# A change to a kernel

A Trainium2 kernel in Tile. Each change is traced through the code before it is run; then its result is given, and at the end why.

## The reference

~~~python
import numpy as np
import jax
import jax.numpy as jnp
def _softmax(x, axis=-1):
    return jax.nn.softmax(x, axis=axis)
def _gelu(x):
    return jax.nn.gelu(x, approximate=True)
def _silu(x):
    return jax.nn.silu(x)
def _sigmoid(x):
    return jax.nn.sigmoid(x)
def _layernorm(x, axis=-1, eps=1e-05):
    m = jnp.mean(x, axis=axis, keepdims=True)
    v = jnp.var(x, axis=axis, keepdims=True)
    return (x - m) / jnp.sqrt(v + eps)
def _scatter_add(tgt, idx, src, axis=0):
    return tgt.at[idx].add(src)
def _segment_sum(src, seg, n):
    return jax.ops.segment_sum(src, seg, n)
kernel_name = 'mk_seq_postln_d1_jaxref_r4_b56138'
def setup_inputs(seed: int=0):
    np.random.seed(seed)
    _w = jnp.asarray
    def _L0_attn_setup():
        import jax, jax.numpy as jnp
        import numpy as np
        import math
        D_MODEL = 512
        NUM_HEADS = 16
        HEAD_DIM = D_MODEL // NUM_HEADS
        key = jax.random.key(seed)
        k_x, k_wqkv, k_bqkv, k_wo, k_bo = jax.random.split(key, 5)
        B, S = (2, 512)
        scale = 1.0 / math.sqrt(D_MODEL)
        return {'x': jax.random.normal(k_x, (B, S, D_MODEL), dtype=jnp.float32), 'w_qkv': jax.random.normal(k_wqkv, (3 * D_MODEL, D_MODEL), dtype=jnp.float32) * scale, 'b_qkv': jax.random.normal(k_bqkv, (3 * D_MODEL,), dtype=jnp.float32) * 0.01, 'w_out': jax.random.normal(k_wo, (D_MODEL, D_MODEL), dtype=jnp.float32) * scale, 'b_out': jax.random.normal(k_bo, (D_MODEL,), dtype=jnp.float32) * 0.01}
    _L0_attn_in = _L0_attn_setup()
    def _L0_ffn_setup():
        import jax, jax.numpy as jnp
        import numpy as np
        ZERO_POINT = 128.0
        def _dequant(wq, scale):
            return (wq.astype(jnp.float32) - ZERO_POINT) * scale[:, None]
        key = jax.random.key(seed)
        ks = jax.random.split(key, 7)
        H, I = (512, 2048)
        B, S = (2, 512)
        hidden_state = jax.random.normal(ks[0], (B, S, H), dtype=jnp.float32)
        gate_w = jax.random.randint(ks[1], (I, H), 0, 64, dtype=jnp.int32)
        up_w = jax.random.randint(ks[2], (I, H), 0, 64, dtype=jnp.int32)
        down_w = jax.random.randint(ks[3], (H, I), 0, 64, dtype=jnp.int32)
        gate_scale = jax.random.uniform(ks[4], (I,), dtype=jnp.float32) * 0.02
        up_scale = jax.random.uniform(ks[5], (I,), dtype=jnp.float32) * 0.02
        down_scale = jax.random.uniform(ks[6], (H,), dtype=jnp.float32) * 0.02
        return {'hidden_state': hidden_state, 'gate_w': gate_w, 'gate_scale': gate_scale, 'up_w': up_w, 'up_scale': up_scale, 'down_w': down_w, 'down_scale': down_scale}
    _L0_ffn_in = _L0_ffn_setup()
    _d = {'L0_attn_x': _L0_attn_in['x'], 'L0_attn_w_qkv': _L0_attn_in['w_qkv'], 'L0_attn_b_qkv': _L0_attn_in['b_qkv'], 'L0_attn_w_out': _L0_attn_in['w_out'], 'L0_attn_b_out': _L0_attn_in['b_out'], 'L0_ffn_gate_w': _L0_ffn_in['gate_w'], 'L0_ffn_gate_scale': _L0_ffn_in['gate_scale'], 'L0_ffn_up_w': _L0_ffn_in['up_w'], 'L0_ffn_up_scale': _L0_ffn_in['up_scale'], 'L0_ffn_down_w': _L0_ffn_in['down_w'], 'L0_ffn_down_scale': _L0_ffn_in['down_scale']}
    _x0 = _d['L0_attn_x']
    _d['L0_attn_x'] = jax.random.normal(jax.random.fold_in(jax.random.key(seed), 1), (4, 512, 512), dtype=_x0.dtype)
    del _x0
    return _d
def reference(L0_attn_x, L0_attn_w_qkv, L0_attn_b_qkv, L0_attn_w_out, L0_attn_b_out, L0_ffn_gate_w, L0_ffn_gate_scale, L0_ffn_up_w, L0_ffn_up_scale, L0_ffn_down_w, L0_ffn_down_scale):
    def _L0_attn_ref(x, w_qkv, b_qkv, w_out, b_out):
        import jax, jax.numpy as jnp
        import numpy as np
        import math
        D_MODEL = 512
        NUM_HEADS = 16
        HEAD_DIM = D_MODEL // NUM_HEADS
        B, S, D = x.shape
        H, Hd = (NUM_HEADS, HEAD_DIM)
        qkv = jnp.einsum('bsd,ed->bse', x, w_qkv) + b_qkv
        qkv = qkv.reshape(B, S, 3, H, Hd)
        q = jnp.transpose(qkv[:, :, 0], (0, 2, 1, 3))
        k = jnp.transpose(qkv[:, :, 1], (0, 2, 1, 3))
        v = jnp.transpose(qkv[:, :, 2], (0, 2, 1, 3))
        scores = jnp.einsum('bhqd,bhkd->bhqk', q, k) / math.sqrt(Hd)
        causal = jnp.triu(jnp.full((S, S), -jnp.inf, dtype=scores.dtype), k=1)
        scores = scores + causal[None, None]
        attn = jax.nn.softmax(scores, axis=-1)
        out = jnp.einsum('bhqk,bhkd->bhqd', attn, v)
        out = jnp.transpose(out, (0, 2, 1, 3)).reshape(B, S, D)
        return jnp.einsum('bsd,ed->bse', out, w_out) + b_out
    def _L0_ffn_ref(hidden_state, gate_w, gate_scale, up_w, up_scale, down_w, down_scale):
        import jax, jax.numpy as jnp
        import numpy as np
        ZERO_POINT = 128.0
        def _dequant(wq, scale):
            return (wq.astype(jnp.float32) - ZERO_POINT) * scale[:, None]
        Wg = _dequant(gate_w, gate_scale)
        Wu = _dequant(up_w, up_scale)
        Wd = _dequant(down_w, down_scale)
        g = jnp.einsum('bsh,ih->bsi', hidden_state, Wg)
        u = jnp.einsum('bsh,ih->bsi', hidden_state, Wu)
        h = jax.nn.silu(g) * u
        return jnp.einsum('bsi,hi->bsh', h, Wd)
    x = L0_attn_x
    x = _layernorm(x + _L0_attn_ref(x, L0_attn_w_qkv, L0_attn_b_qkv, L0_attn_w_out, L0_attn_b_out), axis=-1)
    x = _layernorm(x + _L0_ffn_ref(x, L0_ffn_gate_w, L0_ffn_gate_scale, L0_ffn_up_w, L0_ffn_up_scale, L0_ffn_down_w, L0_ffn_down_scale), axis=-1)
    return x
_drawn_inputs = setup_inputs
def setup_inputs(seed=0):
    import zlib
    import numpy as np
    out = dict(_drawn_inputs(seed))
    spreads = {}
    factors = {}
    for name, (base, spread) in spreads.items():
        noise = np.random.default_rng([zlib.crc32(name.encode()), seed]).standard_normal(out[name].shape)
        drawn = base * np.exp(spread * noise) if base else spread * noise
        out[name] = jnp.asarray(drawn.astype(out[name].dtype))
    for name, factor in factors.items():
        out[name] = (out[name] * factor).astype(out[name].dtype)
    return out
~~~

## The kernel

This version passes the check below. Lines that stand in the diff are not repeated here, as marked.

~~~python
import math
from contextlib import ExitStack
import concourse.bass as bass
import concourse.tile as tile
from concourse import mybir
from concourse.bass import ts
from concourse.masks import make_identity
from concourse._compat import with_exitstack
F32 = mybir.dt.float32
F32R = mybir.dt.float32r
I32 = mybir.dt.int32
AF = mybir.ActivationFunctionType
ALU = mybir.AluOpType
AX = mybir.AxisListType
PSUM = bass.MemoryType.PSUM
EPS = 1e-5
# ... lines 17 to 29 stand in the diff
    b_out: bass.AP,
    gate_wT: bass.AP,
    gate_s: bass.AP,
    up_wT: bass.AP,
    up_s: bass.AP,
    down_wT: bass.AP,
    down_s: bass.AP,
    out: bass.AP,
):
    nc = tc.nc
    P = 128
    B, D, S = xT.shape
    FF = gate_wT.shape[1]
    HD = 32
    NDC = D // P
# ... lines 45 to 121 stand in the diff
            out=sel[96:100], in_=sel[96:100], compare_op=ALU.not_equal, fill=1.0, base=-r,
            pattern=[[-1, 2], [0, S]], channel_multiplier=1,
# ... lines 124 to 454 stand in the diff
    from concourse.bass_utils import run_bass_kernel_spmd
    a = {k: np.asarray(v) for k, v in inputs.items()}
# ... lines 457 to 469 stand in the diff
        "gate_s": a["L0_ffn_gate_scale"].reshape(FF // 128, 128).T,
        "up_wT": a["L0_ffn_up_w"].T,
        "up_s": a["L0_ffn_up_scale"].reshape(FF // 128, 128).T,
        "down_wT": a["L0_ffn_down_w"].T,
        "down_s": a["L0_ffn_down_scale"].reshape(1, D),
    }
    nc = bacc.Bacc("TRN2", target_bir_lowering=False, num_devices=1)
    arrays, args = {}, []
    for name, v in laid.items():
        v = np.ascontiguousarray(v)
        arrays[f"in_{name}_dram"] = v
        args.append(
            nc.dram_tensor(
                f"in_{name}_dram", v.shape, mybir.dt.from_np(v.dtype), kind="ExternalInput"
# ... lines 484 to 490 stand in the diff
~~~

## The check

Each version is built for the chip and then run in the instruction-level simulator with its race detector on. The run must end, and the outputs must be finite and agree with the reference within bounds. A version can fail by a data race, a semaphore race, a deadlock, NaN or inf, wrong values, a read of memory that it has not written, or a refusal by the build. The simulator fills memory that was never written with NaN and refuses most reads of bytes that still belong to an earlier tile. Tile gives a tile its slot at its first write; tiles of one tag take their slots in the order in which the code first writes them, while other ready work may be reordered; a deadlock over slots is found when the kernel is built.

## Change 1, to the kernel above

~~~diff
--- before.py
+++ after.py
@@ -17,13 +17,25 @@
 ZERO_POINT = 128.0
 MASKED = -3.0e38
 HI, LO = 0, 1
+NBA, NBF = 5, 3
+NKT = 2
+TLS = True
+NU = 71
+GROUP = 4
+PREFETCH = 6
+BACKLOG = 12.0
+CONV = 2
+SLOT = "Q T0 | V S0 S1 a3 | e T1 | S2 | T2 A0 | S3 A1 | T3 M | A2"
+PHI = ("act", "act", "act", "act")
+PLO = ("pool", "pool", "pool", "pool")
 @with_exitstack
 def tile_attention_ffn_postln(
     ctx: ExitStack,
     tc: tile.TileContext,
     x: bass.AP,
     xT: bass.AP,
-    w_qkvT: bass.AP,
+    w_qkT: bass.AP,
+    w_vT: bass.AP,
     b_qk: bass.AP,
     b_v: bass.AP,
     w_outT: bass.AP,
@@ -45,77 +57,115 @@
     NFC = FF // P
     NT = S // P
     NP = D // (2 * HD)
+    NPAIR = B * NP
     QSCALE = 1.0 / math.sqrt(HD)
+    HALF = P // 2
+    DR = bass.MemoryType.DRAM
     const = ctx.enter_context(tc.tile_pool(name="const", bufs=1))
     small = ctx.enter_context(tc.tile_pool(name="small", bufs=4))
-    ps2 = ctx.enter_context(tc.tile_pool(name="ps2", bufs=2, space=PSUM))
-    ps1 = ctx.enter_context(tc.tile_pool(name="ps1", bufs=4, space=PSUM))
-    dram = ctx.enter_context(tc.tile_pool(name="dram", bufs=1, space=bass.MemoryType.DRAM))
-    def bank(name):
-        return ps1.tile([P, S], F32, tag="b1", name=name)
-    def banks2(name):
-        return ps2.tile([P, 2, S], F32, tag="b2", name=name)
+    work = ctx.enter_context(tc.tile_pool(name="work", bufs=2))
+    ps = ctx.enter_context(tc.tile_pool(name="ps", bufs=1, space=PSUM))
+    dram = ctx.enter_context(tc.tile_pool(name="dram", bufs=1, space=DR))
+    def bank(name, fill=False):
+        return ps.tile([P, S], F32, tag="f" if fill else "a", name=name, bufs=NBF if fill else NBA)
+    def u(name, dt=F32R):
+        return work.tile([P, S], dt, tag="u", name=name, bufs=NU)
     ident = const.tile([P, P], F32, name="ident")
     make_identity(nc, ident)
     ident_r = const.tile([P, P], F32R, name="ident_r")
     nc.vector.tensor_copy(ident_r, ident)
-    mask = const.tile([P, 2, P], F32, name="mask")
+    mask = const.tile([P, S], F32, name="mask")
     nc.gpsimd.memset(mask, 0.0)
     nc.gpsimd.affine_select(
-        out=mask, in_=mask, compare_op=ALU.is_ge, fill=MASKED, base=0,
-        pattern=[[0, 2], [-1, P]], channel_multiplier=1,
+        out=mask[:, S - P :], in_=mask[:, S - P :], compare_op=ALU.is_ge, fill=MASKED, base=0,
+        pattern=[[-1, P]], channel_multiplier=1,
     )
-    eps = const.tile([P, NT], F32, name="eps")
+    eps = const.tile([P, 1], F32, name="eps")
     nc.gpsimd.memset(eps, EPS)
-    neghalf = const.tile([P, NT], F32, name="neghalf")
+    neghalf = const.tile([P, 1], F32, name="neghalf")
     nc.gpsimd.memset(neghalf, -0.5)
-    def wtile(pool, name, **kw):
-        return pool.tile([P, 4, D], F32R, tag="w", name=name, **kw)
-    def u4(name):
-        return const.tile([P, 2, S], F32R, tag="u4", name=name, bufs=17)
-    def stage(name, dt=F32):
-        return const.tile([P, S], dt, tag="stage", name=name, bufs=4)
-    def split(hi, lo, src, hi_eng="pool", lo_eng="pool"):
-        if hi_eng == "pool":
-            nc.gpsimd.tensor_scalar(hi, src, 1.0, 1.0, ALU.mult, ALU.mult)
-        elif hi_eng == "dve":
-            nc.vector.tensor_copy(hi, src)
-        else:
-            nc.scalar.copy(hi, src)
-        if lo_eng == "pool":
-            nc.gpsimd.tensor_tensor(lo, src, hi.bitcast(F32), ALU.subtract)
-        else:
-            nc.vector.tensor_tensor(lo, src, hi.bitcast(F32), ALU.subtract)
-    p1 = tc.tile_pool(name="p1", bufs=2)
-    w1 = p1.__enter__()
-    q_dram = dram.tile([B, NDC, 2, P, S], F32, name="q_dram")
-    k_dram = dram.tile([B, NDC, 2, P, S], F32, name="k_dram")
+    q_dram = dram.tile([B, NDC, 3 * P, S], F32, name="q_dram")
+    k_dram = dram.tile([B, NDC, 3 * P, S], F32, name="k_dram")
+    v_dram = dram.tile([B, NT * 2, P, D], F32, name="v_dram")
+    w_dram = dram.tile([3 * NFC, P, S], F32, name="w_dram")
     x1_dram = dram.tile([B * S, D], F32, name="x1_dram")
     bqk_sb = const.tile([P, 2 * NDC], F32, name="bqk_sb")
-    bv_sb = const.tile([HD, D // HD], F32, name="bv_sb")
-    bo_sb = w1.tile([P, D], F32, name="bo_sb", bufs=1)
-    wqkv = {}
-    def load_w(t, c, src, tiles):
-        s = stage(f"ws_{t}_{c}")
+    bv_sb = const.tile([P, D], F32, name="bv_sb")
+    bo_sb = const.tile([P, D], F32, name="bo_sb")
+    ds_sb = const.tile([P, D], F32, name="ds_sb")
+    gs_sb = const.tile([P, NFC], F32, name="gs_sb")
+    us_sb = const.tile([P, NFC], F32, name="us_sb")
+    gh_sb = const.tile([P, NFC], F32, name="gh_sb")
+    gu_sb = const.tile([P, NFC], F32, name="gu_sb")
+    def to_hi(eng, hi, src):
+        if eng == "pool":
+            nc.gpsimd.tensor_scalar(hi, src, 1.0, 1.0, ALU.mult, ALU.mult)
+        elif eng == "dve":
+            nc.vector.tensor_copy(hi, src)
+        else:
+            nc.scalar.copy(hi, src)
+    def to_lo(eng, lo, src, hi):
+        e = nc.gpsimd if eng == "pool" else nc.vector
+        e.tensor_tensor(lo, src, hi.bitcast(F32), ALU.subtract)
+    def split(name, src, hi_eng, lo_eng):
+        hi, lo = u(f"{name}_hi"), u(f"{name}_lo")
+        to_hi(hi_eng, hi, src)
+        to_lo(lo_eng, lo, src, hi)
+        return hi, lo
+    PAIRS = ((HI, HI), (HI, LO), (LO, HI))
+    ws, xs = {}, {}
+    def load_w(t, c, src, engs):
+        s = u(f"ws_{t}_{c}", F32)
         nc.sync.dma_start(s, src)
-        split(tiles[HI][:, c, :], tiles[LO][:, c, :], s, "dve", "dve" if t == 0 else "pool")
-    def weights(t):
-        tiles = [wtile(const, f"wqkv{t}_{h}", bufs=6) for h in (HI, LO)]
-        wqkv[t] = tiles
-        return tiles
-    xs = {}
-    def load_x(b, c, engs=("pool", "pool")):
-        s = stage(f"xs_{b}_{c}")
+        ws[t, c] = split(f"w_{t}_{c}", s, *engs)
+    def load_x(b, c, engs):
+        s = u(f"xs_{b}_{c}", F32)
         nc.sync.dma_start(s, xT[b, ts(c, P), :])
-        t = u4(f"xT_{b}_{c}")
-        split(t[:, HI, :], t[:, LO, :], s, *engs)
-        xs[b, c] = t
-    NKT = 3
-    k_tiles = []
+        xs[b, c] = split(f"x_{b}_{c}", s, *engs)
+    def qk_unit(b, t, hg):
+        a = bank(f"qk_{b}_{t}_{hg}", True)
+        n = 0
+        for c in range(NDC):
+            for hw, hx in PAIRS:
+                nc.tensor.matmul(
+                    a, ws[t, c][hw][:, ts(hg, P)], xs[b, c][hx],
+                    start=(n == 0), stop=(n == 3 * NDC - 1),
+                )
+                n += 1
+        hi, lo = u(f"qkh_{b}_{t}_{hg}"), u(f"qkl_{b}_{t}_{hg}")
+        bias = bqk_sb[:, t * NDC + hg : t * NDC + hg + 1]
+        nc.scalar.activation(hi, a, AF.Identity, bias=bias)
+        nc.vector.scalar_tensor_tensor(lo, a, bias, hi.bitcast(F32), ALU.add, ALU.subtract)
+        dst = (q_dram, k_dram)[t][b, hg].rearrange("(i p) s -> p i s", p=P)
+        twice = hi.bitcast(F32).unsqueeze(1).to_broadcast([P, 2, S])
+        if t == 0:
+            nc.sync.dma_start(dst[:, 0::2, :], twice)
+            nc.sync.dma_start(dst[:, 1, :], lo.bitcast(F32))
+        else:
+            nc.sync.dma_start(dst[:, 0:2, :], twice)
+            nc.sync.dma_start(dst[:, 2, :], lo.bitcast(F32))
+    def v_unit(b, tt):
+        a = bank(f"v_{b}_{tt}", True)
+        n = 0
+        for c in range(NDC):
+            for hx, hw in PAIRS:
+                nc.tensor.matmul(
+                    a, xs[b, c][hx][:, ts(tt, P)], ws[2, c][hw],
+                    start=(n == 0), stop=(n == 3 * NDC - 1),
+                )
+                n += 1
+        v = u(f"v_{b}_{tt}", F32)
+        nc.vector.tensor_tensor(v, a, bv_sb, ALU.add)
+        for l, part in enumerate(split(f"v_{b}_{tt}", v, "act", "pool")):
+            nc.sync.dma_start(v_dram[b, 2 * tt + l], part.bitcast(F32))
+    k_tiles, v_tiles = [], []
     for i in range(NKT):
-        kt = w1.tile([P, 2, S], F32R, name=f"kstack{i}", bufs=1)
-        k_tiles.append(kt)
-    sel = w1.tile([P, 2, S], F32, tag="p", name="sel")
+        k_tiles.append(const.tile([P, 2, S], F32R, name=f"kstack{i}"))
+    for i in range(2):
+        vt = const.tile([P, 2, 2 * NT, HALF], F32R, name=f"vpair{i}")
+        nc.gpsimd.memset(vt.bitcast(F32), 0.0)
+        v_tiles.append(vt)
+    sel = work.tile([P, 2, S], F32, tag="p", name="sel")
     nc.gpsimd.memset(sel[96:100], 0.0)
     for r in (0, 2):
         nc.gpsimd.affine_select(
@@ -124,331 +174,365 @@
         )
     for kt in k_tiles:
         nc.gpsimd.tensor_scalar(kt[96:100], sel[96:100], 1.0, 1.0, ALU.mult, ALU.mult)
-    MM_US = 0.216
-    def qk_unit(b, t, hg):
-        ps = bank(f"qk_{b}_{t}_{hg}")
-        n = 0
-        for c in range(NDC):
-            for hw, hx in ((HI, HI), (HI, LO), (LO, HI)):
-                nc.tensor.matmul(
-                    ps, wqkv[t][hw][:, c, ts(hg, P)], xs[b, c][:, hx, :],
-                    start=(n == 0), stop=(n == 3 * NDC - 1),
-                )
-                n += 1
-        st = u4(f"qks_{b}_{t}_{hg}")
-        bias = bqk_sb[:, t * NDC + hg : t * NDC + hg + 1]
-        nc.scalar.activation(st[:, HI, :], ps, AF.Identity, bias=bias)
-        nc.vector.scalar_tensor_tensor(
-            st[:, LO, :], ps, bias, st[:, HI, :].bitcast(F32), ALU.add, ALU.subtract
+    spread_f = const.tile([8, 4, HD], F32, name="spread_f")
+    nc.gpsimd.memset(spread_f, 0.0)
+    for r in (0, 4):
+        nc.gpsimd.affine_select(
+            out=spread_f, in_=spread_f, compare_op=ALU.not_equal, fill=1.0, base=-r,
+            pattern=[[-1, 4], [0, HD]], channel_multiplier=1,
         )
-        dst = (q_dram, k_dram)[t][b, hg]
-        nc.sync.dma_start(dst.rearrange("l p s -> p l s"), st.bitcast(F32))
-    vs = {}
-    def v_unit(b, tt):
-        ps = bank(f"v_{b}_{tt}")
-        n = 0
-        for c in range(NDC):
-            for hx, hw in ((HI, HI), (HI, LO), (LO, HI)):
-                nc.tensor.matmul(
-                    ps, xs[b, c][:, hx, ts(tt, P)], wqkv[2][hw][:, c, :],
-                    start=(n == 0), stop=(n == 3 * NDC - 1),
-                )
-                n += 1
-        v = u4(f"v_{b}_{tt}").rearrange("p l s -> p (l s)").rearrange(
-            "p (h l d) -> p h l d", l=2, d=HD
-        )
-        ps3 = ps.rearrange("p (h d) -> p h d", d=HD)
-        nc.scalar.copy(v[:, :, HI, :], ps3)
-        nc.vector.tensor_tensor(v[:, :, LO, :], ps3, v[:, :, HI, :].bitcast(F32), ALU.subtract)
-        vs[b, tt] = v
-    qst, kst = {}, {}
+    spread = const.tile([8, 4, HD], F32R, name="spread")
+    nc.gpsimd.tensor_scalar(spread, spread_f, 1.0, 1.0, ALU.mult, ALU.mult)
+    qst, kst, vst = {}, {}, {}
     def load_qk(t):
         b, hp = divmod(t, NP)
-        hg, r0 = hp // 2, (hp % 2) * 2 * HD
-        q = w1.tile([P, 2, S], F32R, tag="qstack", name=f"qst_{t}", bufs=2)
+        hg, r0 = hp // 2, (hp % 2) * 2
+        q = work.tile([P, 2, S], F32R, tag="qstack", name=f"qst_{t}", bufs=NKT)
         k = k_tiles[t % NKT]
-        for dst, src, parts in ((q, q_dram, (HI, LO, HI)), (k, k_dram, (HI, HI, LO))):
-            for i, h in enumerate(parts):
-                nc.sync.dma_start(
-                    dst[i * HD : (i + 1) * HD].bitcast(F32),
-                    src[b, hg, h, r0 : r0 + 2 * HD, :].rearrange("(j d) s -> d j s", j=2),
-                )
+        for dst, src in ((q, q_dram), (k, k_dram)):
+            nc.sync.dma_start(
+                dst[0:96].bitcast(F32),
+                src[b, hg].rearrange("(r h) s -> r h s", h=4)[:, r0 : r0 + 2, :],
+            )
         qst[t], kst[t] = q, k
-    nmax, tot = {}, {}
+    def load_v(t):
+        b, hp = divmod(t, NP)
+        v = v_tiles[t % 2]
+        for j in range(2):
+            h = 2 * hp + j
+            nc.sync.dma_start(
+                v[:, j].bitcast(F32)[:, :, j * HD : (j + 1) * HD],
+                v_dram[b, :, :, h * HD : (h + 1) * HD].rearrange("c p d -> p c d"),
+            )
+        vst[t] = v
+    mx, tot, rt = {}, {}, {}
     def s_unit(t, qt):
         n = (qt + 1) * P
         if qt == 0:
-            nmax[t] = small.tile([P, NT, 2], F32, tag="nmax", name=f"nmax_{t}")
+            mx[t] = small.tile([P, NT, 2], F32, tag="mx", name=f"mx_{t}")
             tot[t] = small.tile([P, NT, 2], F32, tag="tot", name=f"tot_{t}")
         if qt < 2:
-            sc = bank(f"sc_{t}_{qt}")[:, : 2 * n].rearrange("p (j n) -> p j n", j=2)
-        else:
-            sc = banks2(f"sc_{t}_{qt}")[:, :, :n]
+            a = bank(f"sc_{t}_{qt}")
+            sc = [a[:, j * n : (j + 1) * n] for j in range(2)]
+        else:
+            sc = [bank(f"sc_{t}_{qt}_{j}")[:, :n] for j in range(2)]
         for j in range(2):
             nc.tensor.matmul(
-                sc[:, j, :], qst[t][0:96, j, ts(qt, P)], kst[t][0:96, j, :n],
-                start=True, stop=True,
-            )
-        nc.vector.tensor_tensor(sc[:, :, ts(qt, P)], sc[:, :, ts(qt, P)], mask, ALU.add)
-        nm = nmax[t][:, qt, :]
-        nc.vector.tensor_reduce(nm, sc, AX.X, ALU.max, negate=True)
+                sc[j], qst[t][0:96, j, ts(qt, P)], kst[t][0:96, j, :n], start=True, stop=True
+            )
+        for j in range(2):
+            nc.vector.tensor_tensor_reduce(
+                sc[j], sc[j], mask[:, S - n :], 1.0, MASKED, ALU.add, ALU.max,
+                mx[t][:, qt, j : j + 1],
+            )
         nms = small.tile([P, 2], F32, tag="nms", name=f"nms_{t}_{qt}")
-        nc.vector.tensor_scalar(nms, nm, QSCALE, None, ALU.mult)
+        nc.vector.tensor_scalar(nms, mx[t][:, qt, :], -QSCALE, None, ALU.mult)
         for j in range(2):
             nc.scalar.activation(
-                sc[:, j, :], sc[:, j, :], AF.Exp, bias=nms[:, j : j + 1], scale=QSCALE,
+                sc[j], sc[j], AF.Exp, bias=nms[:, j : j + 1], scale=QSCALE,
                 accum_out=tot[t][:, qt, j : j + 1],
             )
-    def lse_unit(t):
-        ln = small.tile([P, NT, 2], F32, tag="ln", name=f"ln_{t}")
-        nc.scalar.activation(ln, tot[t], AF.Ln)
-        a = small.tile([P, NT, 2], F32, tag="lse", name=f"lse_{t}")
-        nc.vector.scalar_tensor_tensor(a, ln, -1.0 / QSCALE, nmax[t], ALU.mult, ALU.add)
-        ahl = small.tile([P, NT, 2, 2], F32R, tag="lsehl", name=f"lsehl_{t}")
-        nc.vector.tensor_copy(ahl[:, :, HI, :], a)
-        nc.vector.tensor_tensor(ahl[:, :, LO, :], a, ahl[:, :, HI, :].bitcast(F32), ALU.subtract)
-        ps = bank(f"lset_{t}")
+    def rows(name, hl, k):
+        a = bank(name)
         for qt in range(NT):
-            nc.tensor.transpose(
-                ps[0:4, ts(qt, P)].bitcast(F32R),
-                ahl[:, qt, :, :].rearrange("p l j -> p (l j)"), ident_r,
-            )
-        for j in range(2):
-            nc.scalar.copy(qst[t][96:100, j, :], ps[0:4, :])
-    pT = {}
+            nc.tensor.transpose(a[0:k, ts(qt, P)].bitcast(F32R), hl[:, qt], ident_r)
+        return a
+    def max_unit(t):
+        hl = small.tile([P, NT, 2, 2], F32R, tag="mhl", name=f"mhl_{t}")
+        nc.vector.tensor_scalar(hl[:, :, HI, :], mx[t], -1.0, None, ALU.mult)
+        nc.vector.scalar_tensor_tensor(
+            hl[:, :, LO, :], mx[t], -1.0, hl[:, :, HI, :].bitcast(F32), ALU.mult, ALU.subtract
+        )
+        a = rows(f"mrow_{t}", hl.rearrange("p t l j -> p t (l j)"), 4)
+        for j in range(2):
+            nc.scalar.copy(qst[t][96:100, j, :], a[0:4, :])
+    pT, avs = {}, {}
     def st_unit(t, kc):
         n = S - kc * P
         if kc >= 2:
-            st = bank(f"st_{t}_{kc}")[:, : 2 * n].rearrange("p (j n) -> p j n", j=2)
-        else:
-            st = banks2(f"st_{t}_{kc}")[:, :, :n]
+            a = bank(f"st_{t}_{kc}")
+            st = [a[:, j * n : (j + 1) * n] for j in range(2)]
+        else:
+            st = [bank(f"st_{t}_{kc}_{j}")[:, :n] for j in range(2)]
+        p = work.tile([P, 2, S], F32, tag="p", name=f"p_{t}_{kc}")[:, :, :n]
         for j in range(2):
             nc.tensor.matmul(
-                st[:, j, :], kst[t][0:100, j, ts(kc, P)], qst[t][0:100, j, kc * P :],
+                st[j], kst[t][0:100, j, ts(kc, P)], qst[t][0:100, j, kc * P :],
                 start=True, stop=True,
             )
-        p = w1.tile([P, 2, S], F32, tag="p", name=f"p_{t}_{kc}")[:, :, :n]
-        nc.scalar.activation(p, st, AF.Exp, scale=QSCALE)
+        if kc >= 2:
+            nc.scalar.activation(
+                p, a[:, : 2 * n].rearrange("p (j n) -> p j n", j=2), AF.Exp, scale=QSCALE
+            )
+        else:
+            for j in range(2):
+                nc.scalar.activation(p[:, j, :], st[j], AF.Exp, scale=QSCALE)
         nc.gpsimd.affine_select(
             out=p[:, :, :P], in_=p[:, :, :P], compare_op=ALU.is_ge, fill=0.0, base=0,
             pattern=[[0, 2], [1, P]], channel_multiplier=-1,
         )
-        hl = w1.tile([P, 2, 2, n], F32R, tag=f"pT{kc}", name=f"pT_{t}_{kc}", bufs=1)
-        split(hl[:, HI], hl[:, LO], p, "dve", "pool")
+        hl = work.tile([P, 2, 2, n], F32R, tag=f"pT{kc}", name=f"pT_{t}_{kc}", bufs=1)
+        to_hi(PHI[kc], hl[:, HI], p)
+        to_lo(PLO[kc], hl[:, LO], p, hl[:, HI])
         pT[t, kc] = hl
-    oT = {}
-    oT_f = {}
-    def av_unit(t, j):
-        b, hp = divmod(t, NP)
-        h = 2 * hp + j
-        hg = h // 4
-        av = bank(f"av_{t}_{j}")
-        n = 0
-        for kc in range(NT):
+    def av_unit(t, kc):
+        if kc == 0:
+            avs[t] = bank(f"av_{t}")
+        hl = pT.pop((t, kc))
+        for j in range(2):
             for l in (HI, LO):
                 nc.tensor.matmul(
-                    av[0:64, kc * P :],
-                    vs[b, kc][:, h, :, :].rearrange("p l d -> p (l d)"),
-                    pT[t, kc][:, l, j, :],
-                    start=(n == 0), stop=(n == 2 * NT - 1),
+                    avs[t][:, kc * P :], vst[t][:, j, 2 * kc : 2 * kc + 2, :].rearrange("p l d -> p (l d)"), hl[:, l, j, :],
+                    start=(kc == j == l == 0), stop=(kc == NT - 1 and j == l == 1),
                 )
-                n += 1
-        low = w1.tile([HD, S], F32, tag="vlow", name=f"vlow_{t}_{j}")
-        nc.scalar.copy(low, av[HD : 2 * HD, :])
-        if h % 4 == 0:
-            oT_f[b, hg] = w1.tile([P, S], F32, tag="oTf", name=f"oTf_{b}_{hg}")
+    oT, oT_f = {}, {}
+    def end_unit(t):
+        b, hp = divmod(t, NP)
+        hg, odd = hp // 2, hp % 2
+        a = avs.pop(t)
+        low = u(f"vlow_{t}", F32)
+        nc.scalar.copy(low[0:HALF], a[HALF:P, :])
+        if not odd:
+            oT_f[b, hg] = u(f"oTf_{b}_{hg}", F32)
+            rt[b, hg] = small.tile([P, NT, 4], F32, tag="rt", name=f"rt_{b}_{hg}")
         o = oT_f[b, hg]
-        r = (h % 4) * HD
-        nc.vector.scalar_tensor_tensor(
-            o[r : r + HD, :], av[0:HD, :], bv_sb[:, h : h + 1], low, ALU.add, ALU.add
+        nc.vector.tensor_tensor(
+            o[odd * HALF : (odd + 1) * HALF], a[0:HALF, :], low[0:HALF], ALU.add
         )
-        if h % 4 == 3:
-            t4 = u4(f"oT_{b}_{hg}")
-            split(t4[:, HI, :], t4[:, LO, :], o)
-            oT[b, hg] = t4
+        r = rt[b, hg]
+        nc.vector.reciprocal(r[:, :, 2 * odd : 2 * odd + 2], tot[t])
+        if odd:
+            hl = small.tile([P, NT, 2, 4], F32R, tag="rhl", name=f"rhl_{b}_{hg}")
+            nc.vector.tensor_copy(hl[:, :, HI, :], r)
+            nc.vector.tensor_tensor(
+                hl[:, :, LO, :], r, hl[:, :, HI, :].bitcast(F32), ALU.subtract
+            )
+            a = rows(f"rrow_{t}", hl.rearrange("p t l j -> p t (l j)"), 8)
+            r8 = u(f"r8_{t}")
+            nc.scalar.copy(r8[0:8], a[0:8, :])
+            nc.tensor.matmul(
+                a, spread.rearrange("r h d -> r (h d)"), r8[0:8], start=True, stop=True
+            )
+            nc.vector.tensor_tensor(o, a, o, ALU.mult)
+            oT[b, hg] = split(f"oT_{b}_{hg}", o, "pool", "pool")
     def layernorm(tag, dst, src):
         st = small.tile([P, 6], F32, tag="st", name=f"st_{tag}")
         nc.vector.bn_stats(st, src)
         mv = small.tile([P, 2], F32, tag="mv", name=f"mv_{tag}")
         nc.vector.bn_aggr(mv, st)
         var = small.tile([P, 1], F32, tag="var", name=f"var_{tag}")
-        nc.gpsimd.tensor_tensor(var, mv[:, 1:2], eps[:, 0:1], ALU.add)
+        nc.gpsimd.tensor_tensor(var, mv[:, 1:2], eps, ALU.add)
         rstd = small.tile([P, 1], F32, tag="rstd", name=f"rstd_{tag}")
-        nc.gpsimd.tensor_tensor(rstd, var, neghalf[:, 0:1], ALU.pow)
+        nc.gpsimd.tensor_tensor(rstd, var, neghalf, ALU.pow)
         nc.vector.tensor_scalar(dst, src, mv[:, 0:1], rstd, ALU.subtract, ALU.mult)
+    X1 = {}
     def out_unit(b, tt):
-        xt = w1.tile([P, D], F32, tag="xres", name=f"xres_{b}_{tt}")
-        nc.sync.dma_start(xt, x[ts(b * NT + tt, P), :])
-        nc.gpsimd.tensor_tensor(xt, xt, bo_sb, ALU.add)
-        ps = bank(f"op_{b}_{tt}")
+        t = u(f"xres_{b}_{tt}", F32)
+        nc.sync.dma_start(t, x[ts(b * NT + tt, P), :])
+        nc.gpsimd.tensor_tensor(t, t, bo_sb, ALU.add)
+        a = bank(f"op_{b}_{tt}", True)
         n = 0
         for c in range(NDC):
-            for ho, hw in ((HI, HI), (HI, LO), (LO, HI)):
+            for ho, hw in PAIRS:
                 nc.tensor.matmul(
-                    ps, oT[b, c][:, ho, ts(tt, P)], wo[hw][:, c, :],
+                    a, oT[b, c][ho][:, ts(tt, P)], ws[3, c][hw],
                     start=(n == 0), stop=(n == 3 * NDC - 1),
                 )
                 n += 1
-        nc.vector.tensor_tensor(xt, ps, xt, ALU.add)
-        layernorm(f"a{b}_{tt}", xt, xt)
-        nc.sync.dma_start(x1_dram[ts(b * NT + tt, P), :], xt)
-    tiles = weights(0)
+        nc.vector.tensor_tensor(t, a, t, ALU.add)
+        layernorm(f"a{b}_{tt}", t, t)
+        nc.sync.dma_start(x1_dram[ts(b * NT + tt, P), :], t)
+        X1[b, tt] = t
+    def w_source(i):
+        kind, fc = divmod(i, NFC)
+        if kind == 2:
+            return down_wT[ts(fc, P), :]
+        return (gate_wT, up_wT)[kind][:, ts(fc, P)].rearrange("(c p) n -> p c n", p=P)
+    def convert_w(i):
+        s = u(f"wi_{i}", I32)
+        src = w_source(i)
+        nc.sync.dma_start(s if i >= 2 * NFC else s.rearrange("p (c n) -> p c n", n=P), src)
+        w = u(f"wc_{i}")
+        if i % 2:
+            nc.vector.tensor_scalar(w, s, -ZERO_POINT, None, ALU.add)
+        else:
+            nc.gpsimd.tensor_scalar(w, s, -ZERO_POINT, 1.0, ALU.add, ALU.mult)
+        nc.sync.dma_start(w_dram[i], w.bitcast(F32))
+    NG = NFC // GROUP
+    w_order = []
+    for g in range(NG):
+        for fc in range(g * GROUP, (g + 1) * GROUP):
+            w_order += [fc, NFC + fc]
+        w_order += [2 * NFC + fc for fc in range(g * GROUP, (g + 1) * GROUP)]
+    w_stream = [(b, i) for b in range(B) for i in w_order]
+    wf = {}
+    w_pos = [0]
+    def prefetch(b, i):
+        upto = b * len(w_order) + w_order.index(i) + PREFETCH
+        while w_pos[0] < min(upto + 1, len(w_stream)):
+            bb, ii = w_stream[w_pos[0]]
+            w = u(f"w_{bb}_{ii}")
+            nc.sync.dma_start(w.bitcast(F32), w_dram[ii])
+            wf[bb, ii] = w
+            w_pos[0] += 1
+    x1T = {}
+    def x1T_unit(b, c):
+        a = bank(f"tx_{b}_{c}", True)
+        for tt in range(NT):
+            nc.tensor.transpose(a[:, ts(tt, P)], X1[b, tt][:, ts(c, P)], ident)
+        hi, lo = u(f"x1h_{b}_{c}"), u(f"x1l_{b}_{c}")
+        nc.scalar.copy(hi, a)
+        to_lo("dve", lo, a, hi)
+        x1T[b, c] = hi, lo
+    gate_ps, hs = {}, {}
+    def gate_unit(b, fc, up):
+        i = fc + (NFC if up else 0)
+        prefetch(b, i)
+        a = bank(f"gu_{b}_{i}", True)
+        w = wf.pop((b, i))
+        n = 0
+        for c in range(NDC):
+            for l in (HI, LO):
+                nc.tensor.matmul(
+                    a, w[:, ts(c, P)], x1T[b, c][l], start=(n == 0), stop=(n == 2 * NDC - 1)
+                )
+                n += 1
+        if not up:
+            th = u(f"th_{b}_{fc}", F32)
+            nc.scalar.activation(th, a, AF.Tanh, scale=gh_sb[:, fc : fc + 1])
+            nc.vector.scalar_tensor_tensor(th, th, 1.0, a, ALU.add, ALU.mult)
+            gate_ps[b, fc] = th
+        else:
+            h = u(f"h_{b}_{fc}", F32)
+            nc.vector.scalar_tensor_tensor(
+                h, a, gu_sb[:, fc : fc + 1], gate_ps.pop((b, fc)), ALU.mult, ALU.mult
+            )
+            hs[b, fc] = split(f"h_{b}_{fc}", h, "act", "pool")
+    ys = {}
+    def down_unit(b, g, tt):
+        fcs = range(g * GROUP, (g + 1) * GROUP)
+        for fc in fcs:
+            prefetch(b, 2 * NFC + fc)
+        a = bank(f"dn_{b}_{g}_{tt}", True)
+        n = 0
+        for fc in fcs:
+            for l in (HI, LO):
+                nc.tensor.matmul(
+                    a, hs[b, fc][l][:, ts(tt, P)], wf[b, 2 * NFC + fc],
+                    start=(n == 0), stop=(n == 2 * GROUP - 1),
+                )
+                n += 1
+        if g == 0:
+            y = u(f"y_{b}_{tt}", F32)
+            nc.scalar.copy(y, a)
+            ys[b, tt] = y
+            return
+        y = ys[b, tt]
+        nc.vector.tensor_tensor(y, a, y, ALU.add)
+        if g == NG - 1:
+            nc.gpsimd.tensor_tensor(y, y, ds_sb, ALU.mult)
+            nc.gpsimd.tensor_tensor(y, y, X1[b, tt], ALU.add)
+            layernorm(f"f{b}_{tt}", y, y)
+            nc.sync.dma_start(out[ts(b * NT + tt, P), :], y)
+    def ffn_units(b):
+        units = [(0.5, lambda c=c: x1T_unit(b, c)) for c in range(NDC)]
+        for g in range(NG):
+            for fc in range(g * GROUP, (g + 1) * GROUP):
+                units += [(1.73, lambda fc=fc, up=up: gate_unit(b, fc, up)) for up in (0, 1)]
+            units += [(0.43 * GROUP, lambda g=g, tt=tt: down_unit(b, g, tt)) for tt in range(NT)]
+        return units
     for c in range(NDC):
-        load_w(0, c, w_qkvT[ts(c, P), 0:D], tiles)
-        load_x(0, c, ("dve", "dve"))
+        load_w(0, c, w_qkT[ts(c, P), 0:D], ("act", "dve"))
+        load_x(0, c, ("dve", "pool"))
     nc.sync.dma_start(bqk_sb, b_qk)
-    for t in (1, 2):
-        tiles = weights(t)
+    for c in range(NDC):
+        load_w(1, c, w_qkT[ts(c, P), D : 2 * D], ("act", "dve"))
+    for c in range(NDC):
+        load_w(2, c, w_vT[ts(c, P), :], ("act", "dve"))
+    nc.sync.dma_start(bv_sb, b_v.partition_broadcast(P))
+    def late_loads():
+        nc.sync.dma_start(bo_sb, b_out.partition_broadcast(P))
+        nc.sync.dma_start(ds_sb, down_s.partition_broadcast(P))
+        nc.sync.dma_start(gs_sb, gate_s)
+        nc.sync.dma_start(us_sb, up_s)
+        nc.vector.tensor_scalar(gh_sb, gs_sb, 0.5, None, ALU.mult)
+        nc.vector.tensor_tensor(gu_sb, gh_sb, us_sb, ALU.mult)
         for c in range(NDC):
-            load_w(t, c, w_qkvT[ts(c, P), t * D : (t + 1) * D], tiles)
-    nc.sync.dma_start(bv_sb, b_v)
-    nc.sync.dma_start(bo_sb, b_out.partition_broadcast(P))
-    wo = [w1.tile([P, 4, D], F32R, name=f"wo{h}", bufs=1) for h in (HI, LO)]
-    def load_wo():
-        for c in range(NDC):
-            load_w(3, c, w_outT[ts(c, P), :], wo)
-    def qkv_units(b):
-        u = []
-        if b > 0:
-            u.append((0, lambda: [load_x(b, c) for c in range(NDC)]))
-        for hg in range(NDC):
-            for t in range(2):
-                u.append((2.6, lambda t=t, hg=hg: qk_unit(b, t, hg)))
-            u.append((2.6, lambda tt=hg: v_unit(b, tt)))
-        return u
+            load_w(3, c, w_outT[ts(c, P), :], ("act", "pool"))
+    def qk_units(b, hgs):
+        return [(2.6, lambda t=t, hg=hg: qk_unit(b, t, hg)) for hg in hgs for t in range(2)]
+    def v_units(b):
+        return [(2.6, lambda tt=tt: v_unit(b, tt)) for tt in range(NT)]
     fill = []
     def filler(us):
         while fill and us > 0:
             w, f = fill.pop(0)
             f()
             us -= w
-    for _, f in qkv_units(0):
+    for _, f in qk_units(0, [0]) + v_units(0):
         f()
-    load_wo()
-    NPAIR = B * NP
+    fill += qk_units(0, [1, 2, 3])
+    for b in range(1, B):
+        fill.append((0, lambda b=b: [load_x(b, c, ("act", "pool")) for c in range(NDC)]))
+        fill += qk_units(b, [0]) + v_units(b) + qk_units(b, [1, 2, 3])
+    late_loads()
+    converts = list(range(3 * NFC))
+    def convert(n):
+        for _ in range(n):
+            if converts:
+                convert_w(converts.pop(0))
     load_qk(0)
+    load_v(0)
     load_qk(1)
-    for t in range(NPAIR + 2):
+    for qt in range(NT):
+        s_unit(0, qt)
+    max_unit(0)
+    NSUB = len(SLOT.split("|"))
+    def end(t):
+        end_unit(t)
         b, hp = divmod(t, NP)
-        if hp == 0 and b + 1 < B:
-            fill += qkv_units(b + 1)
-        if hp == 2 and b > 0:
-            for tt in range(NT):
-                fill.insert(2 * tt, (2.6, lambda b=b, tt=tt: out_unit(b - 1, tt)))
-        share = sum(w for w, _ in fill) / max(1, (NP - hp) if b < B else 1)
-        s = t < NPAIR
-        st = 0 <= t - 1 < NPAIR
-        av = 0 <= t - 2
-        if av:
-            av_unit(t - 2, 0)
-        if s:
-            s_unit(t, 0)
-            s_unit(t, 1)
-        filler(share / 4)
-        if av:
-            av_unit(t - 2, 1)
-        if st:
-            lse_unit(t - 1)
-        if s:
-            s_unit(t, 2)
-        filler(share / 4)
-        if st:
-            st_unit(t - 1, 0)
-            st_unit(t - 1, 1)
-        if s:
-            s_unit(t, 3)
-        filler(share / 4)
-        if st:
-            st_unit(t - 1, 2)
-            st_unit(t - 1, 3)
-        if t + 2 < NPAIR:
-            load_qk(t + 2)
-        filler(share / 4)
-    for tt in range(NT):
-        out_unit(B - 1, tt)
-    p1.__exit__(None, None, None)
-    w2 = ctx.enter_context(tc.tile_pool(name="p2", bufs=2))
-    gs_sb = w2.tile([P, NFC], F32, name="gs_sb", bufs=1)
-    nc.sync.dma_start(gs_sb, gate_s)
-    us_sb = w2.tile([P, NFC], F32, name="us_sb", bufs=1)
-    nc.sync.dma_start(us_sb, up_s)
-    ds_sb = w2.tile([P, D], F32, name="ds_sb", bufs=1)
-    nc.sync.dma_start(ds_sb, down_s.partition_broadcast(P))
-    wf = {}
-    for i, (name, g) in enumerate(
-        [("g", 0), ("u", 0), ("g", 1), ("u", 1), ("g", 2), ("u", 2), ("g", 3), ("u", 3)]
-        + [("d", g) for g in range(4)]
-    ):
-        w = wtile(const, f"w{name}{g}", bufs=6) if i < 6 else wtile(w2, f"w{name}{g}", bufs=6)
-        for c in range(4):
-            s = stage(f"wi_{name}{g}{c}", I32)
-            if name == "d":
-                src = down_wT[ts(4 * g + c, P), :]
-            else:
-                src = {"g": gate_wT, "u": up_wT}[name][ts(c, P), ts(g, D)]
-            nc.sync.dma_start(s, src)
-            nc.vector.tensor_scalar(w[:, c, :], s, -ZERO_POINT, None, ALU.add)
-        wf[name, g] = w
-    X1, x1T = {}, {}
-    def transpose_x1(b):
-        for tt in range(NT):
-            X1[b, tt] = w2.tile([P, D], F32, tag="x1", name=f"x1_{b}_{tt}", bufs=4)
-            nc.sync.dma_start(X1[b, tt], x1_dram[ts(b * NT + tt, P), :])
-        for c in range(NDC):
-            tp = bank(f"tx_{b}_{c}")
-            for tt in range(NT):
-                nc.tensor.transpose(tp[:, ts(tt, P)], X1[b, tt][:, ts(c, P)], ident)
-            t = w2.tile([P, 2, S], F32R, tag="x1T", name=f"x1T_{b}_{c}", bufs=4)
-            nc.scalar.copy(t[:, HI, :], tp)
-            nc.vector.tensor_tensor(t[:, LO, :], tp, t[:, HI, :].bitcast(F32), ALU.subtract)
-            x1T[b, c] = t
-    def gate_up(b):
-        hs = []
-        for fc in range(NFC):
-            ps = banks2(f"gu_{b}_{fc}")
-            for i, name in enumerate(("g", "u")):
-                n = 0
-                for c in range(NDC):
-                    for h in (HI, LO):
-                        nc.tensor.matmul(
-                            ps[:, i, :], wf[name, fc // 4][:, c, ts(fc % 4, P)], x1T[b, c][:, h, :],
-                            start=(n == 0), stop=(n == 2 * NDC - 1),
-                        )
-                        n += 1
-            g = stage(f"g_{b}_{fc}")
-            nc.scalar.activation(g, ps[:, 0, :], AF.Silu, scale=gs_sb[:, fc : fc + 1])
-            hf = stage(f"hf_{b}_{fc}")
-            nc.vector.scalar_tensor_tensor(
-                hf, ps[:, 1, :], us_sb[:, fc : fc + 1], g, ALU.mult, ALU.mult
-            )
-            h = u4(f"h_{b}_{fc}")
-            split(h[:, HI, :], h[:, LO, :], hf, "act", "dve")
-            hs.append(h)
-        return hs
-    def down(b, hs):
-        for tt in range(NT):
-            ps = bank(f"dn_{b}_{tt}")
-            n = 0
-            for fc in range(NFC):
-                for h in (HI, LO):
-                    nc.tensor.matmul(
-                        ps, hs[fc][:, h, ts(tt, P)], wf["d", fc // 4][:, fc % 4, :],
-                        start=(n == 0), stop=(n == 2 * NFC - 1),
-                    )
-                    n += 1
-            t = w2.tile([P, D], F32, tag="y", name=f"y_{b}_{tt}")
-            nc.vector.tensor_tensor(t, ps, ds_sb, ALU.mult)
-            x1 = stage(f"x1r_{b}_{tt}")
-            nc.sync.dma_start(x1, x1_dram[ts(b * NT + tt, P), :])
-            nc.vector.tensor_tensor(t, t, x1, ALU.add)
-            layernorm(f"f{b}_{tt}", t, t)
-            nc.sync.dma_start(out[ts(b * NT + tt, P), :], t)
-    transpose_x1(0)
-    for b in range(B):
-        hs = gate_up(b)
-        if b + 1 < B:
-            transpose_x1(b + 1)
-        down(b, hs)
+        if hp == NP - 1:
+            fill[0:0] = [(2.6, lambda tt=tt: out_unit(b, tt)) for tt in range(NT)]
+            fill.extend(ffn_units(b))
+    for t in range(NPAIR):
+        b, hp = divmod(t, NP)
+        nxt = t + 1 < NPAIR
+        for i, ops in enumerate(SLOT.split("|")):
+            for op in ops.split():
+                k = op[0]
+                n = int(op[1]) if len(op) > 1 else 0
+                if k == "S" and nxt:
+                    s_unit(t + 1, n)
+                elif k == "M" and nxt:
+                    max_unit(t + 1)
+                elif k == "T":
+                    st_unit(t, n)
+                elif k == "A":
+                    av_unit(t, n)
+                elif k == "E":
+                    end(t)
+                elif k == "a" and t > 0:
+                    av_unit(t - 1, n)
+                elif k == "e" and t > 0:
+                    end(t - 1)
+                elif k == "Q" and t + 2 < NPAIR:
+                    load_qk(t + 2)
+                elif k == "V" and nxt:
+                    load_v(t + 1)
+            left = 0 if b == 0 else BACKLOG
+            steps = (NP - hp) * NSUB - i
+            filler(max(0, sum(w for w, _ in fill) - left) / steps)
+            if b == 0 and i % CONV == 0:
+                convert(1)
+    for op in SLOT.replace("|", " ").split():
+        if op[0] == "a":
+            av_unit(NPAIR - 1, int(op[1]))
+        elif op[0] == "e":
+            end(NPAIR - 1)
+    while converts:
+        convert(1)
+    for _, f in fill:
+        f()
 def kernel(**inputs):
     import numpy as np
     import concourse.bacc as bacc
@@ -457,13 +541,17 @@
     x = a["L0_attn_x"]
     B, S, D = x.shape
     FF = a["L0_ffn_gate_w"].shape[0]
-    b_qkv = a["L0_attn_b_qkv"]
+    w_qkv, b_qkv = a["L0_attn_w_qkv"], a["L0_attn_b_qkv"]
+    def by_dim(v):
+        v = v[: 2 * D].reshape(2 * D // 128, 4, 32, -1)
+        return v.transpose(0, 2, 1, 3).reshape(2 * D, -1)
     laid = {
         "x": x.reshape(B * S, D),
         "xT": x.transpose(0, 2, 1),
-        "w_qkvT": a["L0_attn_w_qkv"].T,
-        "b_qk": b_qkv[: 2 * D].reshape(2 * D // 128, 128).T,
-        "b_v": b_qkv[2 * D :].reshape(D // 32, 32).T,
+        "w_qkT": by_dim(w_qkv).T,
+        "w_vT": w_qkv[2 * D :].T,
+        "b_qk": by_dim(b_qkv).reshape(2 * D // 128, 128).T,
+        "b_v": b_qkv[2 * D :].reshape(1, D),
         "w_outT": a["L0_attn_w_out"].T,
         "b_out": a["L0_attn_b_out"].reshape(1, D),
         "gate_wT": a["L0_ffn_gate_w"].T,
@@ -484,7 +572,7 @@
             ).ap()
         )
     args.append(nc.dram_tensor("out_0_dram", (B * S, D), F32, kind="ExternalOutput").ap())
-    with tile.TileContext(nc) as tc:
+    with tile.TileContext(nc, schedule_with_timeline_sim=TLS) as tc:
         tile_attention_ffn_postln(tc, *args)
     r = run_bass_kernel_spmd(nc, [arrays], core_ids=[0])
     return r.results[0]["out_0_dram"].reshape(B, S, D)
~~~

### Trace

1. Hunks in order.
 - Constants: `NBA, NBF = 5, 3`, `NKT = 2`, `NU = 71`, `SLOT`, `PHI`, `PLO`. `w_qkvT` becomes `w_qkT` and `w_vT`.
 - Pools: PSUM tags `a` (5) and `f` (3); SBUF tag `u` (71 slots of [P, 512]); DRAM tiles `q_dram` and `k_dram` ([B, 4, 384, 512]), `v_dram`, `w_dram`.
 - QKV: `qk_unit` stores hi twice and lo once; `v_unit` goes through DRAM; `k_tiles` drop from three to two; `v_tiles` and `spread` are new.
 - Attention: row maximum by `tensor_tensor_reduce`; `max_unit` replaces `lse_unit`; `end_unit` divides by the sums.
 - FFN: weights converted into `w_dram` and prefetched; tanh replaces Silu; work is cut into filler units.
 - Driver: QKV of batch 0 is mostly moved into `fill`; the loop follows `SLOT`.
 - Host: `by_dim` permutes q and k rows; `schedule_with_timeline_sim=TLS`.

2. PSUM space: 5 + 3 = 8 one-bank tiles. The Trainium skill's PSUM page gives 8 banks of 2 KiB per partition, so the sum fits exactly.

3. SBUF space, in bytes per partition.
 - `work`: `u` 71 x 2048 = 145408; `p` 8192; `qstack` 8192; `pT0..3` 8192 + 6144 + 4096 + 2048 = 20480. Sum 182272.
 - `const`: identities 1024; `mask` 2048; `bv`, `bo`, `ds` 6144; `kstack` 8192; `vpair` 8192; spreads 1024; small items about 352. Sum 26976.
 - `small`: about 480 x 4 = 1920.
 - Total 211168. The Trainium skill's SBUF page leaves about 208 KiB = 212992, so about 1.8 KB remain. No space fault.

4. Does the maximum step hold? `mask[:, S - n :]` for qt=0 is the last 128 columns (triangular); for qt=3 it is all 512, with zeros before the triangle. The inputs are one PSUM operand and one SBUF operand, which is legal. MASKED = -3.0e38 plus a score of ordinary size stays finite, and Exp then gives 0. `mhl` in order (l j) gives rows HI0, HI1, LO0, LO1, matching `sel` with r in (0, 2). This closes.

5. Does the V stacking hold? `v[:, j]` carries head j in columns j*32..j*32+31, the rest zeroed by `nc.gpsimd.memset(vt.bitcast(F32), 0.0)`. Flattened, the stationary is 128 columns: rows 0-63 for hi, 64-127 for lo. `start=(kc == j == l == 0)` is true only for the first matmul, which covers all 512 columns; those of kc > 0 write subranges. `end_unit` adds a[64:128] to a[0:64]. Correct. Whether the builder accepts the zeroing through a bitcast for an F32R matmul is not shown.

6. FFN arithmetic: `th` = (tanh(g*gs/2) + 1)*g_raw, then times u_raw * 0.5*gs*us. That equals silu(g)*u. Weight layout `p c n` matches `w[:, ts(c, P)]`. This closes.

7. Host layout: `by_dim` orders rows in a group of four heads as d*4 + h. `load_qk` reads "(r h) s -> r h s" with r = 96 and takes heads r0, r0+1. The three row blocks are hi, lo, hi for q and hi, hi, lo for k, so the product terms are hi*hi, lo*hi, hi*lo. Correct.

8. Who writes `q_dram` and `k_dram` before each load? Before the loop the code runs `for _, f in qk_units(0, [0]) + v_units(0): f()`. That writes group hg = 0 of batch 0, plus V of batch 0. Then `fill += qk_units(0, [1, 2, 3])` only queues closures; `late_loads()` does not run them.
 - `load_qk(0)`: hp=0, hg=0. Written.
 - `load_qk(1)`: hp=1, hg=0. Written.
 - `s_unit(0, 0..3)` and `max_unit(0)` follow, with no filler.
 - Loop t=0, i=0: the first entry is `Q T0`. `Q` calls `load_qk(2)`: b=0, hp=2, `hg, r0 = hp // 2, ...` = 1, 0. It reads `q_dram[0, 1]` and `k_dram[0, 1]`.
 - `filler(...)` is called only after all ops of that entry, so its first call comes after this read. The first `qk_unit(0, 0, 1)` is traced later.

9. Could Tile's reordering save this read? Dependencies follow code order: the read is traced first, so the later write to `q_dram[0, 1]` is a write after read and waits for it. The read therefore gets bytes never written. The simulator fills such memory with NaN. A middle trip: t=6 loads pair 8 (b=1, hg=0). About 48 of 64 shares of 42 units are done by then, past the 18 that finish batch 1, so that read is fed. Only the early trips read ahead of the writes.

10. Where do the NaNs go? `k = k_tiles[t % NKT]` with t=2, NKT=2 is `k_tiles[0]`, which is also `kst[0]`. In slot 0, `T0` to `T3` for pair 0 come after `Q` and read `kst[0]`. So they read pair 2's K rows, never written: a second fault at the same place. `st` becomes NaN, Exp gives NaN, `p` and `pT` are NaN, then `av`, `oT`, `out_unit` and `out`. Even with written data, each pair t would use the K of pair t+2, giving wrong values.

11. Does the same pattern deadlock? The `qstack` tag has 2 slots, so the q tile of pair 2 needs the slot of `qst[0]`, freed after `T3` of pair 0. `T0` waits for the k load of pair 2 into `k_tiles[0]`. The k load is traced behind the q load on the sync queue. If the queue order were forced, this would be a cycle: q load waits for T3, T3 for the k load, k load for the q load. The k load needs no slot, its previous readers (`s_unit(0, ...)`) are done, and other ready work may be reordered, so it can be scheduled ahead. The `qk_unit` store to `q_dram[0, 1]` waits for `T3(0)` but holds only a few `u` tiles, out of 71. A cycle is possible, not certain.

12. Live `u` tiles in slot 0: 32 of `ws`, 8 of `xs`, about 12 from six filler units, a few from converts; near 55 to 60, under 71. In later batches the QKV units are all drained during b=0, which frees 24 of `ws` and all `xs`. No certain exhaustion shows.

13. Ranking. Certain on every schedule that builds: `load_qk(2)` reads DRAM that no instruction has written, and pair 0's transposed scores consume it through `k_tiles[0]`. Behind it: K overwritten before its last readers (wrong values), and a possible cycle over `qstack` at build. Because unwritten memory is NaN in the simulator, the forecast is that NaN shows in the matmul and Exp results of pair 0; a refusal of the unwritten read itself, or a deadlock, is the next likeliest form.

Verdict before the run: it produces NaN or inf (chance of passing: 3 in 100).

### Result

The version produced NaN or inf.

~~~text
NonfiniteError: k_dram_86 has 98304 nan elements, 100%
~~~

## Trying a fix

Steps 8 to 10 found it: 98304 = 96 x 2 x 512 is pair 2's whole `k_dram` read. `Q` must follow `T3`. Likewise `V` must follow `a3`, whose V tile it overwrites, and all 48 converts must precede the FFN: `CONV = 2` makes 32.

~~~diff
--- before.py
+++ after.py
@@ -25,6 +25,6 @@
 PREFETCH = 6
 BACKLOG = 12.0
-CONV = 2
-SLOT = "Q T0 | V S0 S1 a3 | e T1 | S2 | T2 A0 | S3 A1 | T3 M | A2"
+CONV = 1
+SLOT = "T0 | S0 S1 a3 V | e T1 | S2 | T2 A0 | S3 A1 | T3 Q M | A2"
 PHI = ("act", "act", "act", "act")
 PLO = ("pool", "pool", "pool", "pool")
~~~

Six filler calls precede the first `Q`, so `q_dram[0, 1]` and `k_dram[0, 1]` are written, and pair 0's last K reads precede the load. `V` now waits for `a3`. Batch 0 offers 64 convert steps for 48 tiles, before any prefetch. Space is unchanged. More converts pass through `u` early, but each pair of tiles frees itself. A bound on accuracy or a further hidden slot cycle is the remaining risk. Chance of passing: 80 in 100.

The patched version passed the check.

The patched version passed; it was not run on a chip. By the code the patch cures the unwritten read and both overwrites, though no run tested its three moves alone. "all 48 converts must precede the FFN" is too strong: each need only precede its own prefetch. It gives up issuing the load of pair t+2 at the head of slot t. A third K tile, with `NU = 69` for space and `qstack` held at two slots, would let the K load stay at the head of the slot if the queued writers run first.

## Why change 1 failed

The rule, from the code and the check: a store to DRAM scratch must be issued before its load, since Tile orders conflicting accesses as the code writes them and a later write cannot feed an earlier read. Before the change, batch 0's units all ran before the loop, and `load_qk(t + 2)` stood after three filler calls and refilled one of three K tiles. A chip would read leftover DRAM as Q and K.

The trace in hindsight. The verdict was right, decided by step 8. Step 13 expected the NaN to show in the matmul and Exp results of pair 0, but the message reports it in `k_dram` itself. Step 1's "mostly moved into `fill`" is half: six of the twelve units of batch 0.

Step 9's "About 48 of 64 shares of 42 units" is too low if it means three quarters of the units: the first share is 109.2/64 = 1.7, under 2.6, so every call still runs one weighted unit, and all 42 are done by t=6. Its "Only the early trips" is only t=0 for q and k. Step 12's "six filler units" is eight in slot 0, plus `load_x` of batch 1.

The failing run settles steps 5 and 11: the build accepted the zeroing through a bitcast and found no cycle. Step 10's K overwrite holds by the code. The trace missed two faults that stand by the code but did not show in the failing run: `V` before `a3`, and the down weights that `prefetch` would load from `w_dram` unwritten. The patched version mends both.

To carry over. When producers of a DRAM scratch tensor move into a filler queue, find for each prefetched load the queue entry that writes its group and check that it is issued before the load. Check too that a tile written again in place, as those in `k_tiles` and `v_tiles` are, is refilled only after its last reader in code order; a fresh tile of a tag, such as `qstack`, waits for its slot instead.
